# A change to a kernel

A Trainium2 kernel in Tile for eight cores. Each change is traced through the code before it is run; then its result is given, and at the end why.

## The inputs

From the reference program:

~~~python
kernel_name = 'mk_perceiver_d1_seqx_r2_023283'
~~~

The reference program's inputs, by name, type and shape, before any split over the cores:

~~~text
x: bfloat16 [64, 32, 512]
ctx_768: bfloat16 [64, 257, 384]
L0_xattn_Wq: bfloat16 [512, 1024]
L0_xattn_Wk: bfloat16 [384, 1024]
L0_xattn_Wv: bfloat16 [384, 1024]
L0_xattn_Wo: bfloat16 [1024, 512]
L0_xattn_bo: bfloat16 [512]
L0_attn_Wq: bfloat16 [512, 1024]
L0_attn_Wk: bfloat16 [512, 1024]
L0_attn_Wv: bfloat16 [512, 1024]
L0_attn_Wo: bfloat16 [1024, 512]
L0_attn_rel_bias_emb: bfloat16 [32, 16]
L0_ffn_clip_x: bfloat16 [1]
L0_ffn_clip_down: bfloat16 [1]
L0_ffn_w_gate: bfloat16 [1408, 512]
L0_ffn_w_up: bfloat16 [1408, 512]
L0_ffn_w_down: bfloat16 [512, 1408]
~~~

## The kernel

This version passes the check below.

~~~python
import math
import ml_dtypes
import numpy as np
import concourse.tile as tile
from concourse import mybir
from concourse.replica_groups import get_cc_xor_peer_info
BF = mybir.dt.bfloat16
F32 = mybir.dt.float32
AF = mybir.ActivationFunctionType
OP = mybir.AluOpType
AX = mybir.AxisListType
GROUPS = [list(range(8))]
MAGIC = 12582912.0
OFF = 1536.0
F16 = mybir.dt.float16
def input_shard_spec():
    a = ("core_a", "core_b", "hbm")
    return {
        "x": (a, None, None),
        "ctx_768": (a, None, None),
        "L0_ffn_w_gate": (a, None),
        "L0_ffn_w_up": (a, None),
        "L0_ffn_w_down": (a, None),
    }
def _bucket(rp):
    nb = 16
    out = nb if rp > 0 else 0
    n = abs(rp)
    max_exact = nb // 2
    if n < max_exact:
        return out + n
    v = max_exact + int(
        np.float32(np.log(np.float32(n) / np.float32(max_exact)))
        / np.float32(math.log(128 / max_exact))
        * np.float32(nb - max_exact)
    )
    return out + min(v, nb - 1)
def _consts():
    ident = np.eye(128, dtype=np.float32)
    p = np.arange(128)
    bsel = (p[:, None] % 32 == np.arange(32)[None, :]).astype(np.float32)
    m4 = (p[:, None] // 32 == np.arange(4)[None, :]).astype(np.float32)
    mb = (p[:, None] % 4 == np.arange(4)[None, :]).astype(np.float32)
    m16 = ((p[:, None] // 4) % 16 == np.arange(16)[None, :]).astype(np.float32)
    oh = np.zeros((128, 64), np.float32)
    for m in range(63):
        oh[_bucket(31 - m), m] = 1.0
    rep = np.zeros((128, 128), np.float32)
    rep[0:32] = (np.arange(32)[:, None] == np.arange(128)[None, :] % 32)
    return np.concatenate([ident, bsel, m4, mb, m16, oh, rep], axis=1)
def kernel(tc: tile.TileContext, ins: dict, outs: list) -> None:
    nc = tc.nc
    out = outs[0]
    V, S, T, G = nc.vector, nc.scalar, nc.tensor, nc.gpsimd
    cn = _consts()
    cd = nc.inline_tensor(cn.astype(ml_dtypes.bfloat16), name="cpack")
    cf = nc.inline_tensor(np.eye(128, dtype=np.float32), name="cident")
    NCN = cn.shape[1]
    pools = []
    def enter(p):
        v = p.__enter__()
        pools.append(p)
        return v
    W = enter(tc.sbuf_pool(name="w", bufs=1))
    K = enter(tc.sbuf_pool(name="k", bufs=2))
    D = enter(tc.tile_pool(name="d", bufs=1, space=tile.bass.MemoryType.DRAM))
    PP = enter(tc.psum_pool(name="pp", bufs=1))
    BANKS = {"s": 3, "t": 1, "u": 2, "b": 2}
    streams = {"pre": "ub", "w": "ssst", "mid": "b", "A": "b", "A2": "bbt", "B": "susus", "F": "susbsubt"}
    turn = dict.fromkeys(streams, 0)
    def pa(shape, dt=F32, name="pa", st="mid", tag=None):
        if tag is None:
            tag = streams[st][turn[st] % len(streams[st])]
            turn[st] += 1
        return PP.tile(shape, dt, tag=tag, name=name, bufs=BANKS[tag])
    pid = nc.sync.partition_id()
    wz = W.tile([128, 512], BF, name="wz", tag="wz")
    G.memset(wz[:], 0.0)
    def warm(n, w=512):
        p = pa([128, 512], name="pwarm", st="pre")
        for _ in range(n):
            T.matmul(out=p[:, 0:w], lhsT=wz[:, 0:128], rhs=wz[:, 0:w], start=True, stop=True)
    S.preload_act_table_set("exp_and_others")
    warm(13)
    early = W.tile([128, 12288], BF, name="early", tag="early")
    wq = early[:, 0:4096].rearrange("p (k c) -> p k c", k=4)
    wk = early[:, 4096:7168].rearrange("p (k c) -> p k c", k=3)
    wkT = early[:, 7168:10240].rearrange("p (j d) -> p j d", j=8)
    qT = early[:, 10240:12288].rearrange("p (j t) -> p j t", j=8)
    x_sb = W.tile([128, 2, 512], BF, name="x_sb")
    nc.sync.dma_start(out=x_sb[:], in_=ins["x"].rearrange("(n b) s d -> (b s) n d", n=2))
    cst = W.tile([128, NCN], BF, name="cst")
    nc.scalar.dma_start(out=cst[:], in_=cd[:, :])
    ident = cst[:, 0:128]
    bsel = cst[:, 128:160]
    m4 = cst[:, 160:164]
    mb = cst[:, 164:168]
    m16 = cst[:, 168:184]
    ohr = cst[:, 184:248]
    rep = cst[:, 248:376]
    def wsrc(key):
        return ins[key].rearrange("(k p) c -> p k c", p=128)
    def wload(key, kchunks, cols, name, tag=None):
        t = W.tile([128, kchunks, cols], BF, name=name, tag=tag or name)
        nc.sync.dma_start(out=t[:], in_=wsrc(key))
        return t
    nc.sync.dma_start(out=wk, in_=wsrc("L0_xattn_Wk"))
    for i in range(2):
        nc.sync.dma_start(out=wq[:, 2 * i:2 * i + 2, :], in_=wsrc("L0_xattn_Wq")[:, 2 * i:2 * i + 2, :])
    raw = W.tile([128, 2048], BF, name="raw", tag="raw")
    wr = raw[0:88, :].rearrange("p (n h) -> p n h", n=4)
    wg_r = wr[:, 0:2, :]
    wu_r = wr[:, 2:4, :]
    nc.sync.dma_start(out=wg_r, in_=ins["L0_ffn_w_gate"].rearrange("(n p) h -> p n h", p=88))
    nc.sync.dma_start(out=wu_r, in_=ins["L0_ffn_w_up"].rearrange("(n p) h -> p n h", p=88))
    ctx = ins["ctx_768"]
    ctxn = W.tile([128, 8, 2, 384], BF, name="ctxn", tag="ctxn")
    ctxl = W.tile([8, 384], BF, name="ctxl")
    nc.scalar.dma_start(out=ctxl[:], in_=ctx[:, 256, :])
    for b in range(0, 8, 2):
        nc.sync.dma_start(out=ctxn[:, b:b + 2], in_=ctx[b:b + 2, 0:256, :].rearrange("b (p k) d -> p b k d", k=2))
    wv = wload("L0_xattn_Wv", 3, 1024, "wv")
    wo = wload("L0_xattn_Wo", 8, 512, "wo", tag="wo")
    bo = W.tile([128, 512], BF, name="bo")
    nc.scalar.dma_start(out=bo[:], in_=ins["L0_xattn_bo"][:].partition_broadcast(128))
    identf = W.tile([128, 128], F32, name="identf")
    nc.scalar.dma_start(out=identf[:], in_=cf[:, :])
    clips = W.tile([128, 2], BF, name="clips")
    nc.scalar.dma_start(out=clips[:, 0:1], in_=ins["L0_ffn_clip_x"][:].partition_broadcast(128))
    nc.scalar.dma_start(out=clips[:, 1:2], in_=ins["L0_ffn_clip_down"][:].partition_broadcast(128))
    emb = W.tile([32, 16], BF, name="emb")
    nc.scalar.dma_start(out=emb[:], in_=ins["L0_attn_rel_bias_emb"][:, :])
    aq = wload("L0_attn_Wq", 4, 1024, "aq")
    ak = wload("L0_attn_Wk", 4, 1024, "ak")
    av = wload("L0_attn_Wv", 4, 1024, "av")
    ao = wload("L0_attn_Wo", 8, 512, "ao")
    wd_r = W.tile([64, 1, 1408], BF, name="wd_r", tag="x3")
    nc.sync.dma_start(out=wd_r[:, 0, :], in_=ins["L0_ffn_w_down"][:, :])
    nhalf = W.tile([128, 2], F32, name="nhalf")
    G.memset(nhalf[:], -0.5)
    offs = W.tile([128, 1], F32, name="offs")
    G.memset(offs[:], OFF)
    plm = []
    for tt in range(2):
        t = W.tile([128, 4, 32], BF, name=f"plm{tt}")
        G.memset(t[:], 0.0)
        plm.append(t)
    def ln_stats(xt, nm):
        st = K.tile([128, 6], F32, name="st" + nm, bufs=1)
        mv = K.tile([128, 2], F32, name="mv" + nm, bufs=1)
        ve = K.tile([128, 1], F32, name="ve" + nm, bufs=1)
        rs = K.tile([128, 1], F32, name="rs" + nm, bufs=1)
        V.bn_stats(out=st[:], in_=xt)
        V.bn_aggr(out=mv[:], in_=st[:])
        V.tensor_scalar_add(ve[:], mv[:, 1:2], 1e-5)
        G.tensor_tensor(out=rs[:], in0=ve[:], in1=nhalf[:, 0:1], op=OP.pow)
        return mv[:, 0:1], rs[:]
    def cp(eng, dst, src):
        if eng is S:
            S.copy(out=dst, in_=src)
        else:
            V.tensor_copy(dst, src)
    def transpose_to(dst, src, eng, st, n=4):
        p = pa([128, n, 128], BF, name="ptr", st=st)
        for k in range(n):
            T.transpose(out=p[:, k, :], in_=src[:, k * 128:(k + 1) * 128], identity=ident)
        cp(eng, dst, p[:])
    xnT = W.tile([128, 4, 256], BF, name="xnT", tag="xnT")
    for tt in range(2):
        mu, rs = ln_stats(x_sb[:, tt, :], f"a{tt}")
        xn = K.tile([128, 512], BF, name="xn", tag=f"xn{tt}", bufs=1)
        V.tensor_scalar(out=xn[:], in0=x_sb[:, tt, :], scalar1=mu, scalar2=rs, op0=OP.subtract, op1=OP.mult)
        transpose_to(xnT[:, :, tt * 128:(tt + 1) * 128], xn, (V, S)[tt], "pre")
    for j2 in range(4):
        p = pa([128, 2, 384], BF, name="pwk", st="w")
        for jj in range(2):
            j = j2 * 2 + jj
            for c in range(3):
                T.transpose(out=p[:, jj, c * 128:(c + 1) * 128], in_=wk[:, c, j * 128:(j + 1) * 128], identity=ident)
        cp(S if j2 % 2 else V, wkT[:, 2 * j2:2 * j2 + 2, :], p[:])
    def q_mm(out, j, ks):
        for k in ks:
            T.matmul(out=out, lhsT=wq[:, k, j * 128:(j + 1) * 128], rhs=xnT[:, k, :], start=(k == 0), stop=(k == 3))
    def q_cp(j0, n, src):
        if j0 % 2:
            S.mul(out=qT[:, j0:j0 + n, :], in_=src, mul=0.125)
        else:
            V.tensor_scalar_mul(qT[:, j0:j0 + n, :], src, 0.125)
    pq = [pa([128, 1, 256], name="pq", st="pre") for _ in range(4)]
    for ks in ((0, 1), (2, 3)):
        for j in range(4):
            q_mm(pq[j][:, 0, :], j, ks)
    for j in range(4):
        q_cp(j, 1, pq[j][:])
    for j0, n in ((4, 1), (5, 1), (6, 1), (7, 1)):
        p = pa([128, n, 256], name="pq", st="pre")
        for i in range(n):
            q_mm(p[:, i, :], j0 + i, range(4))
        q_cp(j0, n, p[:])
    gT = W.tile([128, 3, 8, 16, 32], BF, name="gT", tag="gT")
    def make_g(half, jqs, st, cs=(0, 1, 2)):
        for jq in jqs:
            for c in cs:
                pp = [pa([128, 4, 4, 32], name=f"pg{par}", st=st) for par in range(2)]
                for jj in range(4):
                    j = jq * 4 + jj
                    for par in range(2):
                        r = slice(par * 64, par * 64 + 64)
                        T.matmul(out=pp[par][:, jj].rearrange("p b s -> p (b s)"), lhsT=wkT[r, j, c * 128:(c + 1) * 128], rhs=qT[r, j, half * 128:(half + 1) * 128], start=True, stop=True)
                for par in range(2):
                    dst = gT[:, c, half * 4:half * 4 + 4].rearrange("p b (j q) s -> p q j b s", q=2)[:, par, jq * 4:jq * 4 + 4]
                    cp(S if par else V, dst, pp[par][:])
    ctxT = W.tile([128, 8, 3, 257], BF, name="ctxT", tag="ctxT")
    ctxlR = W.tile([128, 3, 2, 16, 4], BF, name="ctxlR")
    def ctx_last():
        pl = pa([128, 3, 8], BF, name="pctl", tag="t")
        for c in range(3):
            T.transpose(out=pl[:, c, :], in_=ctxl[:, c * 128:(c + 1) * 128], identity=ident[0:8, 0:8])
        V.tensor_copy(ctxT[:, :, :, 256].rearrange("p b c -> p c b"), pl[:])
        ctxlT = W.tile([128, 3, 8], BF, name="ctxlT")
        V.tensor_copy(ctxlT[:], pl[:])
        for c in range(3):
            G.tensor_copy(ctxlR[:, c], ctxlT[:, c].rearrange("p (t b) -> p t b", t=2).unsqueeze(2).to_broadcast((128, 2, 16, 4)))
    def ctx_t(b):
        p = pa([128, 3, 256], BF, name="pct", tag="t" if b < 1 else "b")
        for c in range(3):
            for k in range(2):
                T.transpose(out=p[:, c, k * 128:(k + 1) * 128], in_=ctxn[:, b, k, c * 128:(c + 1) * 128], identity=ident)
        cp(S if b % 2 else V, ctxT[:, b, :, 0:256], p[:])
    plast = [W.tile([128, 4, 4], BF, name=f"plast{tt}") for tt in range(2)]
    xs = {}
    def x_scores(u):
        b, g = divmod(u, 4)
        ps = pa([128, 512], name="ps", tag="s")
        for c in range(3):
            T.matmul(out=ps[:, 0:257], lhsT=gT[:, c, b, 4 * g:4 * g + 4, :].rearrange("p h s -> p (h s)"), rhs=ctxT[:, b, c, :], start=(c == 0), stop=(c == 2))
        nm = K.tile([128, 1], F32, name="nm", tag="nm", bufs=4)
        V.tensor_reduce(out=nm[:], in_=ps[:, 0:257], axis=AX.X, op=OP.max, negate=True)
        sm = K.tile([128, 1], F32, name="sm", tag="sm", bufs=4)
        P = K.tile([128, 258], BF, name="P", tag="P", bufs=5)
        xs["exp"] = S.activation(out=P[:, 0:257], in_=ps[:, 0:257], func=AF.Exp, bias=nm[:], accum_out=sm[:])
        xs[u] = (P, sm)
    def x_norm(u):
        b, g = divmod(u, 4)
        P, sm = xs[u]
        ri = K.tile([128, 1], F32, name="ri", tag="ri", bufs=4)
        V.reciprocal(ri[:], sm[:])
        G.tensor_scalar(out=P[:, 0:257], in0=P[:, 0:257], scalar1=ri[:], scalar2=1.0, op0=OP.mult, op1=OP.mult)
        G.tensor_copy(plast[b // 4][:, g:g + 1, b % 4], P[:, 256:257])
    def x_trans(u):
        b, g = divmod(u, 4)
        P = xs.pop(u)[0]
        if g == 0:
            xs["pt"] = pa([128, 2, 512], BF, name="ppt", tag="t")
        pt = xs["pt"]
        for k in range(2):
            T.transpose(out=pt[:, k, g * 128:(g + 1) * 128], in_=P[:, k * 128:(k + 1) * 128], identity=ident)
        if g == 3:
            ptS = K.tile([128, 2, 512], BF, name="ptS", tag="ptS")
            xs["cp"] = V.tensor_copy(ptS[:], pt[:])
            xs["ptS", b] = ptS
    def x_pv(b, c):
        ptS = xs["ptS", b]
        pu = pa([128, 512], name="pu", tag="u")
        for k in range(2):
            T.matmul(out=pu[:], lhsT=ctxn[:, b, k, c * 128:(c + 1) * 128], rhs=ptS[:, k, :], start=(k == 0), stop=(k == 1))
        cp(V if c == 1 else S, gT[:, c, b], pu[:].rearrange("p (h s) -> p h s", h=16))
    qq = W.tile([128, 2048], BF, name="qq", tag="qq")
    qg = qq[0:88, 0:1024].rearrange("p (n h) -> p n h", n=2)
    qu = qq[0:88, 1024:2048].rearrange("p (n h) -> p n h", n=2)
    scl = {}
    def later(f, **kw):
        with tc.issue_after(xs["cp"].ins):
            f(**kw)
    def wquant(src, q, np_, n, f, nm):
        mx = W.tile([np_, n], F32, name="mx" + nm)
        if n == 1:
            mp = W.tile([np_, 2], F32, name="mp" + nm)
            for i in range(2):
                later(V.tensor_reduce, out=mp[:, i:i + 1], in_=src[:, 0, i * f // 2:(i + 1) * f // 2], axis=AX.X, op=OP.max, apply_absolute_value=True)
            later(V.tensor_reduce, out=mx[:], in_=mp[:], axis=AX.X, op=OP.max)
        else:
            for i in range(n):
                V.tensor_reduce(out=mx[:, i:i + 1], in_=src[:, i, :], axis=AX.X, op=OP.max, apply_absolute_value=True)
        sc = W.tile([np_, n], F32, name="sc" + nm)
        V.tensor_scalar_mul(sc[:], mx[:], 1.0 / 127.0)
        iv = W.tile([np_, n], F32, name="iv" + nm)
        V.reciprocal(iv[:], sc[:])
        for i in range(n):
            for f0 in range(0, f, 512):
                w = min(512, f - f0)
                qf = K.tile([128, 512], F32, name="qf", tag="qf", bufs=2)
                G.tensor_scalar(out=qf[0:np_, 0:w], in0=src[:, i, f0:f0 + w], scalar1=iv[:, i:i + 1], scalar2=MAGIC, op0=OP.mult, op1=OP.add)
                G.tensor_scalar(out=q[:, i, f0:f0 + w], in0=qf[0:np_, 0:w], scalar1=-MAGIC, scalar2=1.0, op0=OP.add, op1=OP.mult)
        scl[nm] = sc
    mine_gu = W.tile([128, 2, 4, 176], BF, name="mine_gu")
    mine_d = W.tile([128, 11, 64], BF, name="mine_d")
    ms = D.tile([352], F32, name="ms")
    msd = D.tile([64], F32, name="msd")
    alls = D.tile([8, 352], F32, name="alls")
    alld = D.tile([8, 64], F32, name="alld")
    sflat = D.tile([2, 1408], F32, name="sflat")
    def ffn_tr():
        for a, q in ((0, qg), (1, qu)):
            p = pa([128, 4, 176], BF, name="pwg")
            for hc in range(4):
                for n in range(2):
                    T.transpose(out=p[:, hc, n * 88:(n + 1) * 88], in_=q[:, n, hc * 128:(hc + 1) * 128], identity=ident[0:88, 0:88])
            V.tensor_copy(mine_gu[:, a], p[:])
        nc.sync.dma_start(out=ms[0:176].rearrange("(n p) -> p n", p=88), in_=scl["g"][:])
        nc.sync.dma_start(out=ms[176:352].rearrange("(n p) -> p n", p=88), in_=scl["u"][:])
    ffw = {}
    def ffn_gather():
        w_gu = W.tile([128, 2, 4, 8, 176], BF, name="w_gu", tag="early")
        with tc.collective(replica_groups=GROUPS, shared_outs=[w_gu[:], alls[:]], sems=2) as cc:
            s0, s2 = cc.sems
            i2 = cc.remote_dma_broadcast_einops(alls[:].flatten(), ms[:], remote_sem=s2, repeat="R c -> S (R c)")
            i0 = cc.remote_dma_broadcast_einops(w_gu[:], mine_gu[:], remote_sem=s0, repeat="R p a h i -> S p a h R i")
            cc.wait_inc(s2, i2, acquire=[alls[:]])
            cc.wait_inc(s0, i0, acquire=[w_gu[:]])
        for a in range(2):
            nc.sync.dma_start(out=sflat[a].rearrange("(r j) -> r j", r=8), in_=alls[:, a * 176:(a + 1) * 176])
        sgu = W.tile([128, 2, 11], F32, name="sgu")
        for a in range(2):
            nc.sync.dma_start(out=sgu[:, a, :], in_=sflat[a].rearrange("(c p) -> p c", p=128))
        ffw["gu"], ffw["sgu"] = w_gu, sgu
    def ffn_down():
        qd = W.tile([64, 1, 1408], BF, name="qd", tag="ctxn")
        wquant(wd_r[:], qd, 64, 1, 1408, "d")
        p = pa([128, 11, 64], BF, name="pwd", st="A2")
        for c in range(11):
            T.transpose(out=p[:, c, :], in_=qd[:, 0, c * 128:(c + 1) * 128], identity=ident[0:64, 0:64])
        cp(S, mine_d[:], p[:])
        nc.sync.dma_start(out=msd[:].rearrange("(p n) -> p n", n=1), in_=scl["d"][:])
        w_dn = W.tile([128, 8, 11, 64], BF, name="w_dn")
        with tc.collective(replica_groups=GROUPS, shared_outs=[w_dn[:], alld[:]], sems=2) as cc:
            s1, s2 = cc.sems
            i2 = cc.remote_dma_broadcast_einops(alld[:].flatten(), msd[:], remote_sem=s2, repeat="R c -> S (R c)")
            i1 = cc.remote_dma_broadcast_einops(w_dn[:], mine_d[:], remote_sem=s1, repeat="R p c h -> S p R c h")
            ffw["sent"] = cc.last_trigger
            cc.wait_inc(s2, i2, acquire=[alld[:]])
            cc.wait_inc(s1, i1, acquire=[w_dn[:]])
        sdn = W.tile([128, 512], F32, name="sdn")
        nc.sync.dma_start(out=sdn[:], in_=alld[:].flatten().partition_broadcast(128))
        ffw["dn"], ffw["sdn"] = w_dn, sdn
    vl = W.tile([128, 16, 64], BF, name="vl")
    bias = W.tile([128, 16, 32], BF, name="bias")
    xb = W.tile([128, 2, 512], F32, name="xb", tag="xb")
    x1T = W.tile([128, 4, 256], BF, name="x1T", tag="xnT")
    mxa = W.tile([128, 2], F32, name="mxa")
    def make_vl():
        for n in range(2):
            p = pa([128, 8, 64], name="pvl")
            for c in range(3):
                T.matmul(out=p[:].rearrange("p h j -> p (h j)"), lhsT=ctxlR[:, c].rearrange("p t h b -> p (t h b)"), rhs=wv[:, c, n * 512:(n + 1) * 512], start=(c == 0), stop=(c == 2))
            V.tensor_tensor(out=vl[:, n * 8:(n + 1) * 8, :], in0=p[:], in1=m16[:, n * 8:(n + 1) * 8].unsqueeze(2).to_broadcast((128, 8, 64)), op=OP.mult)
    def make_bias():
        pb = pa([32, 32, 16], name="pbias")
        for k in range(32):
            T.matmul(out=pb[:, k, :], lhsT=ohr[0:32, 31 - k:63 - k], rhs=emb[:], start=True, stop=True)
        b32 = W.tile([32, 16, 32], BF, name="b32")
        V.tensor_copy(b32[:].rearrange("p h k -> p k h"), pb[:])
        pb2 = pa([128, 512], name="pbias2")
        T.matmul(out=pb2[:], lhsT=rep[0:32, :], rhs=b32[:].rearrange("p h k -> p (h k)"), start=True, stop=True)
        V.tensor_copy(bias[:].rearrange("p h k -> p (h k)"), pb2[:])
    x2 = xb
    x3 = W.tile([128, 2, 512], F32, name="x3", tag="x3")
    def outproj(tt):
        st = "AB"[tt]
        am = W.tile([128, 4, 4, 4], BF, name=f"am{tt}")
        for g in range(4):
            V.tensor_tensor(out=am[:, g], in0=plast[tt][:, g, :].unsqueeze(1).to_broadcast((128, 4, 4)), in1=m4.unsqueeze(2).to_broadcast((128, 4, 4)), op=OP.mult)
        r = slice(tt * 64, tt * 64 + 64)
        p = pa([128, 4, 32], name="ppl", st=st)
        T.matmul(out=p[r], lhsT=am[:].rearrange("p g h b -> p (g h b)"), rhs=bsel.unsqueeze(1).to_broadcast((128, 4, 32)), start=True, stop=True)
        V.tensor_tensor(out=plm[tt][r], in0=p[r], in1=mb[r].unsqueeze(2).to_broadcast((64, 4, 32)), op=OP.mult)
        oT = W.tile([128, 8, 128], BF, name=f"oT{tt}")
        for jq in range(2):
            p = pa([128, 4, 128], name="po", st=st)
            for jj in range(4):
                j = jq * 4 + jj
                T.matmul(out=p[:, jj, :], lhsT=vl[:, 2 * j:2 * j + 2, :].rearrange("p h j -> p (h j)"), rhs=plm[tt][:].rearrange("p b s -> p (b s)"), start=True, stop=False, skip_group_check=True)
                for c in range(3):
                    for hh in range(2):
                        h = 2 * j + hh
                        T.matmul(out=p[hh * 64:(hh + 1) * 64, jj, :].rearrange("p (b s) -> p b s", b=4), lhsT=wv[:, c, h * 64:(h + 1) * 64], rhs=gT[:, c, tt * 4:tt * 4 + 4, h, :], start=False, stop=(c == 2), skip_group_check=True)
            cp(S if jq else V, oT[:, jq * 4:jq * 4 + 4, :], p[:])
        p = pa([128, 512], name="px1", st=st)
        for j in range(8):
            T.matmul(out=p[:], lhsT=oT[:, j, :], rhs=wo[:, j, :], start=(j == 0), stop=(j == 7))
        x1 = xb[:, tt, :]
        V.tensor_tensor(out=x1, in0=p[:], in1=x1, op=OP.add)
        mu, rs = ln_stats(x1, f"b{tt}")
        xn = K.tile([128, 512], BF, name="xn", tag=f"xn{tt}", bufs=1)
        V.tensor_scalar(out=xn[:], in0=x1, scalar1=mu, scalar2=rs, op0=OP.subtract, op1=OP.mult)
        transpose_to(x1T[:, :, tt * 128:(tt + 1) * 128], xn, S, st)
    def selfattn(tt):
        st = ("A2", "B")[tt]
        qkv = W.tile([128, 3, 1024], BF, name=f"qkv{tt}", tag="qq" if tt else "raw")
        q2 = qkv[:, 0, :].rearrange("p (j t) -> p j t", j=8)
        k2 = qkv[:, 1, :].rearrange("p (j t) -> p j t", j=8)
        v2 = qkv[:, 2, :]
        ts = slice(tt * 128, (tt + 1) * 128)
        o2 = W.tile([128, 8, 128], BF, name=f"o2{tt}", tag=f"oT{tt}")
        eTs = []
        for hf in range(2):
            js = slice(hf * 4, hf * 4 + 4)
            for dst, w, e in ((q2, aq, S), (k2, ak, V)):
                p = pa([128, 4, 128], name="pqk", st=st)
                for jj in range(4):
                    j = hf * 4 + jj
                    for k in range(4):
                        T.matmul(out=p[:, jj, :], lhsT=w[:, k, j * 128:(j + 1) * 128], rhs=x1T[:, k, ts], start=(k == 0), stop=(k == 3))
                cp(e, dst[:, js, :], p[:])
            sb = K.tile([128, 4, 2, 32], F32, name="sb2", tag=f"sb{tt}{hf}", bufs=1)
            for par in range(2):
                p = pa([128, 4, 32], name="ps2", st=st)
                r = slice(par * 64, par * 64 + 64)
                for jj in range(4):
                    for bb in range(4):
                        t0 = bb * 32
                        T.matmul(out=p[bb * 32:(bb + 1) * 32, jj, :], lhsT=q2[r, hf * 4 + jj, t0:t0 + 32], rhs=k2[r, hf * 4 + jj, t0:t0 + 32], start=True, stop=True, tile_position=(par * 64, bb * 32))
                V.tensor_tensor(out=sb[:, :, par, :], in0=p[:], in1=bias[:].rearrange("p (j q) k -> p j q k", q=2)[:, js, par, :], op=OP.add)
            nm = K.tile([128, 8], F32, name="nm2", tag=f"nm2{tt}{hf}", bufs=1)
            sbv = sb[:].rearrange("p j q k -> p (j q) k")
            V.tensor_reduce(out=nm[:], in_=sbv, axis=AX.X, op=OP.max, negate=True)
            V.tensor_tensor(out=sbv, in0=sbv, in1=nm[:].unsqueeze(2).to_broadcast((128, 8, 32)), op=OP.add)
            e = K.tile([128, 8, 32], BF, name="e2", tag=f"e{tt}{hf}", bufs=1)
            xs["exp", tt, hf] = S.activation(out=e[:], in_=sbv, func=AF.Exp)
            sm = K.tile([128, 8], F32, name="sm2", tag=f"sm2{tt}{hf}", bufs=1)
            V.tensor_reduce(out=sm[:], in_=e[:], axis=AX.X, op=OP.add)
            ri = K.tile([128, 8], F32, name="ri2", tag=f"ri2{tt}{hf}", bufs=1)
            V.reciprocal(ri[:], sm[:])
            V.tensor_tensor(out=e[:], in0=e[:], in1=ri[:].unsqueeze(2).to_broadcast((128, 8, 32)), op=OP.mult)
            eT = K.tile([128, 8, 32], BF, name="eT", tag=f"eT{tt}{hf}", bufs=1)
            V.transpose(out=eT[:].rearrange("p h k -> p (h k)"), in_=e[:].rearrange("p h k -> p (h k)"))
            eTs.append(eT)
        for n in range(2):
            p = pa([128, 512], name="pv", st=st)
            for k in range(4):
                T.matmul(out=p[:], lhsT=x1T[:, k, ts], rhs=av[:, k, n * 512:(n + 1) * 512], start=(k == 0), stop=(k == 3))
            cp(S, v2[:, n * 512:(n + 1) * 512], p[:])
        for hf in range(2):
            eT = eTs[hf]
            for bb in range(4):
                r = slice(bb * 32, bb * 32 + 32)
                p = pa([128, 4, 32], name="po2", st=st)
                for hh in range(8):
                    h = hf * 8 + hh
                    T.matmul(out=p[(h % 2) * 64:(h % 2) * 64 + 64, hh // 2, :], lhsT=v2[r, h * 64:(h + 1) * 64], rhs=eT[r, hh, :], start=True, stop=True, tile_position=(bb * 32, (h % 2) * 64))
                if bb % 2 or tt == 0:
                    xs["o2", tt] = S.copy(out=o2[:, hf * 4:hf * 4 + 4, bb * 32:bb * 32 + 32], in_=p[:])
                else:
                    V.tensor_copy(o2[:, hf * 4:hf * 4 + 4, bb * 32:bb * 32 + 32], p[:])
        return o2
    def post2(tt, o2):
        st = K.tile([128, 2, 6], F32, name=f"stc{tt}", bufs=1)
        mv = K.tile([128, 2], F32, name=f"mvc{tt}", bufs=1)
        ve = K.tile([128, 1], F32, name=f"vec{tt}", bufs=1)
        rs_ = K.tile([128, 1], F32, name=f"rsc{tt}", bufs=1)
        for n in range(2):
            cs = slice(n * 256, n * 256 + 256)
            p = pa([128, 256], name="px2", st=("A2", "B")[tt])
            for j in range(8):
                xs["px2"] = T.matmul(out=p[:], lhsT=o2[:, j, :], rhs=ao[:, j, cs], start=(j == 0), stop=(j == 7))
            V.tensor_tensor(out=x2[:, tt, cs], in0=p[:], in1=x2[:, tt, cs], op=OP.add)
            V.bn_stats(out=st[:, n, :], in_=x2[:, tt, cs])
        V.bn_aggr(out=mv[:], in_=st[:].rearrange("p n s -> p (n s)"))
        V.tensor_scalar_add(ve[:], mv[:, 1:2], 1e-5)
        with tc.issue_after(ffw["sent"].ins):
            G.tensor_tensor(out=rs_[:], in0=ve[:], in1=nhalf[:, 0:1], op=OP.pow)
        mu, rs = mv[:, 0:1], rs_[:]
        V.tensor_scalar(out=x3[:, tt, :], in0=x2[:, tt, :], scalar1=mu, scalar2=None, op0=OP.subtract)
        mc = K.tile([128, 1], F32, name=f"mc{tt}", bufs=1)
        V.tensor_reduce(out=mc[:], in_=x3[:, tt, :], axis=AX.X, op=OP.max, apply_absolute_value=True)
        V.tensor_tensor(out=mxa[:, tt:tt + 1], in0=mc[:], in1=rs, op=OP.mult)
        S.activation(out=x3[:, tt, :], in_=x3[:, tt, :], func=AF.Copy, scale=rs)
    ctx_t(0)
    ctx_last()
    wquant(wg_r, qg, 88, 2, 512, "g")
    wquant(wu_r, qu, 88, 2, 512, "u")
    make_g(0, (0, 1), "pre")
    sg = W.tile([128, 2], F32, name="sg")
    sgrow = W.tile([1, 2, 128], F32, name="sgrow")
    def make_sg():
        with tc.issue_after(xs["exp"].ins), tc.issue_after(xs["cp"].ins):
            S.activation(out=sg[:], in_=clips[:], func=AF.Tanh, scale=0.5)
            V.tensor_scalar(out=sg[:], in0=sg[:], scalar1=1.0, scalar2=0.5 / 127.0, op0=OP.add, op1=OP.mult)
            V.tensor_copy(sgrow[:], sg[0:1, :].unsqueeze(2).to_broadcast((1, 2, 128)))
    def make_xb():
        for tt in range(2):
            G.tensor_tensor(out=xb[:, tt, :], in0=x_sb[:, tt, :], in1=bo[:], op=OP.add)
    extra = {
        0: [lambda: ctx_t(1)], 3: [lambda: ctx_t(2)], 5: [lambda: ctx_t(3)],
        9: [lambda: ctx_t(4)], 13: [lambda: ctx_t(5)],
        15: [ffn_tr, ffn_gather], 17: [lambda: ctx_t(6)], 21: [lambda: ctx_t(7)],
        19: [make_vl], 20: [make_bias], 22: [make_xb], 24: [lambda: outproj(0)], 26: [make_sg],
    }
    for i in range(6):
        extra.setdefault(8 + i, []).append(lambda i=i: make_g(1, (i // 3,), "mid", (i % 3,)))
    for u in range(32 + 8):
        if u < 32:
            x_scores(u)
        if 0 <= u - 1 < 32:
            x_norm(u - 1)
        if 0 <= u - 2 < 32:
            x_trans(u - 2)
        if u >= 6 and (u - 6) % 4 < 3 and (u - 6) // 4 < 8:
            x_pv((u - 6) // 4, (u - 6) % 4)
        for f in extra.get(u, ()):
            f()
    ffn_down()
    outproj(1)
    o2s = {tt: selfattn(tt) for tt in (1, 0)}
    with tc.issue_after(xs["o2", 0].ins):
        S.preload_act_table(AF.Silu)
    for tt in (1, 0):
        post2(tt, o2s[tt])
    w_gu, w_dn, sgu, sdn = ffw["gu"], ffw["dn"], ffw["sgu"], ffw["sdn"]
    def global_scale(mx, idx):
        m1 = W.tile([128, 1], F32, name=f"m1{idx}")
        V.tensor_reduce(out=m1[:], in_=mx, axis=AX.X, op=OP.max)
        pt = pa([1, 128], name="pmt", st="F")
        tr = T.transpose(out=pt[:], in_=m1[:], identity=identf[:])
        with tc.issue_after(tr.ins):
            if idx == 0:
                px3_t(0)
            warm(5 if idx else 3, 384)
        m3 = W.tile([1, 1], F32, name=f"m3{idx}")
        V.tensor_reduce(out=m3[:], in_=pt[:], axis=AX.X, op=OP.max)
        allm = W.tile([1, 8, 1], F32, name=f"allm{idx}")
        with tc.collective(replica_groups=GROUPS, shared_outs=[allm[:]], sems=1) as cc:
            (sx,) = cc.sems
            inc = cc.remote_dma_broadcast_einops(allm[:], m3[:], remote_sem=sx, repeat="R p f -> S p R f")
            cc.wait_inc(sx, inc, acquire=[allm[:]])
        pb_ = pa([128, 8], name="pmb", st="F")
        mm = T.matmul(out=pb_[:], lhsT=sgrow[:, idx, :], rhs=allm[:].rearrange("p r f -> p (r f)"), start=True, stop=True)
        with tc.issue_after(mm.ins):
            warm(4, 256) if idx else warm(6, 384)
        sc = W.tile([128, 1], F32, name=f"gsc{idx}")
        V.tensor_reduce(out=sc[:], in_=pb_[:], axis=AX.X, op=OP.max)
        iv = W.tile([128, 1], F32, name=f"giv{idx}")
        V.reciprocal(iv[:], sc[:])
        return sc, iv
    x3T = W.tile([128, 4, 256], F32, name="x3T", tag="raw")
    def px3_t(tt):
        px3 = pa([128, 4, 128], name="px3", tag="s")
        for c in range(4):
            T.transpose(out=px3[:, c, :], in_=x3[:, tt, c * 128:(c + 1) * 128], identity=identf[:])
        S.copy(out=x3T[:, :, tt * 128:(tt + 1) * 128], in_=px3[:])
    with tc.issue_after(xs["px2"].ins):
        warm(8, 512)
    px3_t(1)
    sx, ix = global_scale(mxa[:], 0)
    xqT = W.tile([128, 4, 256], BF, name="xqT", tag="xnT")
    def clamp(o, t):
        V.tensor_scalar(out=t, in0=t, scalar1=OFF + 127.0, scalar2=OFF - 128.0, op0=OP.min, op1=OP.max)
        return V.tensor_scalar(out=o, in0=t, scalar1=-OFF, scalar2=None, op0=OP.add)
    xqh = K.tile([128, 4, 256], F16, name="xqh", tag="xqh", bufs=1)
    for c in (1, 2):
        S.activation(out=xqh[:, c, :], in_=x3T[:, c, :], func=AF.Identity, scale=ix[:], bias=offs[:])
    for c in (0, 3):
        V.tensor_scalar(out=xqh[:, c, :], in0=x3T[:, c, :], scalar1=ix[:], scalar2=OFF, op0=OP.mult, op1=OP.add)
        last = clamp(xqT[:, c, :], xqh[:, c, :])
        if c == 0:
            for c in (1, 2):
                clamp(xqT[:, c, :], xqh[:, c, :])
    gc = W.tile([128, 2, 11], F32, name="gc")
    with tc.issue_after(last.ins):
        V.tensor_scalar(out=gc[:], in0=sgu[:], scalar1=sx[:], scalar2=None, op0=OP.mult)
    hT = W.tile([128, 11, 256], F32, name="hT", tag="ctxT")
    mxh = W.tile([128, 11], F32, name="mxh")
    wf = w_gu[:].rearrange("p a h r i -> p a h (r i)")
    for c in range(11):
        p = [pa([128, 256], name=f"pgu{a}", st="F") for a in range(2)]
        for a in range(2):
            for k in range(4):
                T.matmul(out=p[a][:], lhsT=wf[:, a, k, c * 128:(c + 1) * 128], rhs=xqT[:, k, :], start=(k == 0), stop=(k == 3))
        th = K.tile([128, 256], F32, name="th", tag="f1", bufs=5)
        S.activation(out=th[:], in_=p[0][:], func=AF.Silu, scale=gc[:, 0, c:c + 1])
        V.scalar_tensor_tensor(out=hT[:, c, :], in0=p[1][:], scalar=gc[:, 1, c:c + 1], in1=th[:], op0=OP.mult, op1=OP.mult)
        V.tensor_reduce(out=mxh[:, c:c + 1], in_=hT[:, c, :], axis=AX.X, op=OP.max, apply_absolute_value=True)
    sh, ih = global_scale(mxh[:], 1)
    hq = W.tile([128, 11, 256], BF, name="hq", tag="wo")
    hh = W.tile([128, 11, 256], F16, name="hh", tag="ctxn")
    for tt in range(2):
        ts = slice(tt * 128, tt * 128 + 128)
        parts = ((0, 2, V), (2, 4, S), (6, 3, V), (9, 2, G)) if tt == 0 else ((0, 6, S), (6, 3, V), (9, 2, G))
        for c0, n, eng in parts:
            h, o = hT[:, c0:c0 + n, ts], hh[:, c0:c0 + n, ts]
            if eng is S:
                S.activation(out=o, in_=h, func=AF.Identity, scale=ih[:], bias=offs[:])
            else:
                eng.tensor_scalar(out=o, in0=h, scalar1=ih[:], scalar2=OFF, op0=OP.mult, op1=OP.add)
            clamp(hq[:, c0:c0 + n, ts], o)
    every = W.tile([128, 2, 2, 8, 256], BF, name="every", tag="gT")
    NPC = 4
    ev = every[:]
    with tc.collective(replica_groups=GROUPS, shared_outs=[every[:]], sems=NPC + 1) as cc:
        for i in range(NPC):
            tt, n = divmod(i, 2)
            cs = slice(n * 256, (n + 1) * 256)
            p = pa([128, 256], name="py", tag="s")
            for c in range(11):
                T.matmul(out=p[:].rearrange("p (r h) -> p r h", r=4), lhsT=hq[:, c, tt * 128:(tt + 1) * 128], rhs=w_dn[:, n * 4:(n + 1) * 4, c, :], start=(c == 0), stop=(c == 10))
            t1 = K.tile([128, 256], F32, name="y1", tag="f1", bufs=5)
            V.scalar_tensor_tensor(out=t1[:], in0=p[:], scalar=sh[:], in1=sdn[:, cs], op0=OP.mult, op1=OP.mult)
            V.tensor_tensor(out=ev[:, tt, n, 0, :], in0=t1[:], in1=x2[:, tt, cs], op=OP.add)
        for arm in tc.SwitchCoreId([mybir.EngineType.Pool], n=256):
            rank = arm.logical % 8
            first = arm.logical - rank
            peers = {r: get_cc_xor_peer_info(first + r, r, node_id_4=arm.node_id_4) for r in range(1, 8)}
            if rank:
                to = peers[rank]
                for i in range(NPC):
                    tt, n = divmod(i, 2)
                    cc.remote_dma(ev[:, tt, n, rank, :], ev[:, tt, n, 0, :], remote_sem=cc.sems[i], local_sem=cc.sems[NPC], pid=to.peer_pid, routing_id=to.peer_routing_id, dma_engine_mask=to.peer_dma_mask)
                cc.wait_inc(cc.sems[NPC], NPC * to.peer_dma_mask.bit_count(), acquire_for_writing=[ev[:, :, :, 0, :]], block_collective=True)
            else:
                cc.wait_entry_barrier(synchronizes=[ev[:, :, :, 7, :]])
                for i in range(NPC):
                    tt, n = divmod(i, 2)
                    cc.wait_inc(cc.sems[i], sum(p.peer_dma_mask.bit_count() for p in peers.values()), acquire=[ev[:, tt, n, 1:8]])
    dst = out.rearrange("(r t b) s (n c) -> (b s) t n r c", r=8, t=2, n=2)
    for i in range(NPC):
        tt, n = divmod(i, 2)
        with tc.If(pid == 0):
            nc.sync.dma_start(out=dst[:, tt, n], in_=ev[:, tt, n])
    for p_ in reversed(pools):
        p_.__exit__(None, None, None)
~~~

## The check

Each version is built for the chip and then run in the instruction-level simulator with its race detector on. The run must end, and the outputs must be finite and agree with the reference within bounds. A version can fail by a data race, a semaphore race, a deadlock, NaN or inf, wrong values, a read of memory that it has not written, or a refusal by the build. The simulator fills memory that was never written with NaN and refuses most reads of bytes that still belong to an earlier tile. Tile gives a tile its slot at its first write; tiles of one tag take their slots in the order in which the code first writes them, while other ready work may be reordered; a deadlock over slots is found when the kernel is built.

## Change 1, to the kernel above

~~~diff
--- before.py
+++ after.py
@@ -424,14 +424,14 @@
             nm = K.tile([128, 8], F32, name="nm2", tag=f"nm2{tt}{hf}", bufs=1)
             sbv = sb[:].rearrange("p j q k -> p (j q) k")
             V.tensor_reduce(out=nm[:], in_=sbv, axis=AX.X, op=OP.max, negate=True)
-            V.tensor_tensor(out=sbv, in0=sbv, in1=nm[:].unsqueeze(2).to_broadcast((128, 8, 32)), op=OP.add)
+            G.tensor_tensor(out=sbv, in0=sbv, in1=nm[:].unsqueeze(2).to_broadcast((128, 8, 32)), op=OP.add)
             e = K.tile([128, 8, 32], BF, name="e2", tag=f"e{tt}{hf}", bufs=1)
             xs["exp", tt, hf] = S.activation(out=e[:], in_=sbv, func=AF.Exp)
             sm = K.tile([128, 8], F32, name="sm2", tag=f"sm2{tt}{hf}", bufs=1)
             V.tensor_reduce(out=sm[:], in_=e[:], axis=AX.X, op=OP.add)
             ri = K.tile([128, 8], F32, name="ri2", tag=f"ri2{tt}{hf}", bufs=1)
             V.reciprocal(ri[:], sm[:])
-            V.tensor_tensor(out=e[:], in0=e[:], in1=ri[:].unsqueeze(2).to_broadcast((128, 8, 32)), op=OP.mult)
+            G.tensor_tensor(out=e[:], in0=e[:], in1=ri[:].unsqueeze(2).to_broadcast((128, 8, 32)), op=OP.mult)
             eT = K.tile([128, 8, 32], BF, name="eT", tag=f"eT{tt}{hf}", bufs=1)
             V.transpose(out=eT[:].rearrange("p h k -> p (h k)"), in_=e[:].rearrange("p h k -> p (h k)"))
             eTs.append(eT)
@@ -442,16 +442,17 @@
             cp(S, v2[:, n * 512:(n + 1) * 512], p[:])
         for hf in range(2):
             eT = eTs[hf]
+            p = pa([128, 4, 128], name="po2", st=st)
             for bb in range(4):
                 r = slice(bb * 32, bb * 32 + 32)
-                p = pa([128, 4, 32], name="po2", st=st)
                 for hh in range(8):
                     h = hf * 8 + hh
-                    T.matmul(out=p[(h % 2) * 64:(h % 2) * 64 + 64, hh // 2, :], lhsT=v2[r, h * 64:(h + 1) * 64], rhs=eT[r, hh, :], start=True, stop=True, tile_position=(bb * 32, (h % 2) * 64))
-                if bb % 2 or tt == 0:
-                    xs["o2", tt] = S.copy(out=o2[:, hf * 4:hf * 4 + 4, bb * 32:bb * 32 + 32], in_=p[:])
-                else:
-                    V.tensor_copy(o2[:, hf * 4:hf * 4 + 4, bb * 32:bb * 32 + 32], p[:])
+                    T.matmul(out=p[(h % 2) * 64:(h % 2) * 64 + 64, hh // 2, bb * 32:bb * 32 + 32], lhsT=v2[r, h * 64:(h + 1) * 64], rhs=eT[r, hh, :], start=True, stop=True, tile_position=(bb * 32, (h % 2) * 64))
+            if tt == 0 and hf == 1:
+                V.tensor_copy(o2[:, 4:6, :], p[:, 0:2])
+                xs["o2", tt] = S.copy(out=o2[:, 6:8, :], in_=p[:, 2:4])
+            else:
+                cp(V if tt and hf else S, o2[:, hf * 4:hf * 4 + 4, :], p[:])
         return o2
     def post2(tt, o2):
         st = K.tile([128, 2, 6], F32, name=f"stc{tt}", bufs=1)
@@ -473,7 +474,10 @@
         V.tensor_scalar(out=x3[:, tt, :], in0=x2[:, tt, :], scalar1=mu, scalar2=None, op0=OP.subtract)
         mc = K.tile([128, 1], F32, name=f"mc{tt}", bufs=1)
         V.tensor_reduce(out=mc[:], in_=x3[:, tt, :], axis=AX.X, op=OP.max, apply_absolute_value=True)
-        V.tensor_tensor(out=mxa[:, tt:tt + 1], in0=mc[:], in1=rs, op=OP.mult)
+        if tt:
+            V.tensor_tensor(out=mxa[:, 1:2], in0=mc[:], in1=rs, op=OP.mult)
+        else:
+            V.scalar_tensor_tensor(out=mxa[:, 0:1], in0=mc[:], scalar=rs, in1=mxa[:, 1:2], op0=OP.mult, op1=OP.max)
         S.activation(out=x3[:, tt, :], in_=x3[:, tt, :], func=AF.Copy, scale=rs)
     ctx_t(0)
     ctx_last()
@@ -518,14 +522,17 @@
         post2(tt, o2s[tt])
     w_gu, w_dn, sgu, sdn = ffw["gu"], ffw["dn"], ffw["sgu"], ffw["sdn"]
     def global_scale(mx, idx):
-        m1 = W.tile([128, 1], F32, name=f"m1{idx}")
-        V.tensor_reduce(out=m1[:], in_=mx, axis=AX.X, op=OP.max)
+        m1 = mx
+        if idx:
+            m1 = W.tile([128, 1], F32, name="m1")
+            V.tensor_reduce(out=m1[:], in_=mx, axis=AX.X, op=OP.max)
+            m1 = m1[:]
         pt = pa([1, 128], name="pmt", st="F")
-        tr = T.transpose(out=pt[:], in_=m1[:], identity=identf[:])
+        tr = T.transpose(out=pt[:], in_=m1, identity=identf[:])
         with tc.issue_after(tr.ins):
             if idx == 0:
                 px3_t(0)
-            warm(5 if idx else 3, 384)
+            warm(6 if idx else 3, 384)
         m3 = W.tile([1, 1], F32, name=f"m3{idx}")
         V.tensor_reduce(out=m3[:], in_=pt[:], axis=AX.X, op=OP.max)
         allm = W.tile([1, 8, 1], F32, name=f"allm{idx}")
@@ -551,7 +558,7 @@
     with tc.issue_after(xs["px2"].ins):
         warm(8, 512)
     px3_t(1)
-    sx, ix = global_scale(mxa[:], 0)
+    sx, ix = global_scale(mxa[:, 0:1], 0)
     xqT = W.tile([128, 4, 256], BF, name="xqT", tag="xnT")
     def clamp(o, t):
         V.tensor_scalar(out=t, in0=t, scalar1=OFF + 127.0, scalar2=OFF - 128.0, op0=OP.min, op1=OP.max)
@@ -580,6 +587,7 @@
         S.activation(out=th[:], in_=p[0][:], func=AF.Silu, scale=gc[:, 0, c:c + 1])
         V.scalar_tensor_tensor(out=hT[:, c, :], in0=p[1][:], scalar=gc[:, 1, c:c + 1], in1=th[:], op0=OP.mult, op1=OP.mult)
         V.tensor_reduce(out=mxh[:, c:c + 1], in_=hT[:, c, :], axis=AX.X, op=OP.max, apply_absolute_value=True)
+    warm(3, 384)
     sh, ih = global_scale(mxh[:], 1)
     hq = W.tile([128, 11, 256], BF, name="hq", tag="wo")
     hh = W.tile([128, 11, 256], F16, name="hh", tag="ctxn")
~~~

### Trace

1. The hunks in order.
 - Softmax in `selfattn`: two `V.tensor_tensor` become `G.tensor_tensor`, one on `sbv` (F32, SBUF, tag `sb{tt}{hf}`) with `nm`, one on `e` (BF, SBUF) with `ri`.
 - PV in `selfattn`: four `po2` tiles [128, 4, 32] per `hf` become one [128, 4, 128] F32 tile per `hf`. The matmul output moves to columns `bb*32:bb*32+32`. The copies to `o2` become one per `hf`, or two for `tt == 0, hf == 1`.
 - `post2`: `mxa[:, 0:1]` becomes max(mc*rs, mxa[:, 1:2]) for tt=0.
 - `global_scale`: `m1` is `mx` itself for idx 0; the warm count goes from 5 to 6 for idx 1.
 - The call passes `mxa[:, 0:1]`.
 - `warm(3, 384)` is added before the second `global_scale`.

2. Pool legality of the softmax operands. `sb`, `nm`, `e` and `ri` all come from `K`, an SBUF pool, so the rule that GpSimd cannot access PSUM is kept. The `to_broadcast` operand is a zero step in the last free dim; `make_xb` and `ctx_last` already run Pool ops, the latter with a broadcast input. `e` is BF with an F32 `ri`; mixed input dtypes on Pool are converted through fp32 in the elementwise path. In place with identical patterns, each element is read before it is written. No reduction is involved, so low-precision accumulation does not arise. Legal.

3. Pool ordering. The `sb` chain is V add (PSUM plus bias), V reduce, G add, S exp, V reduce, V reciprocal, G mult, V transpose. Every pair touches tiles that Tile tracks, so semaphores are generated. Could a Pool instruction block in a cycle? Before `selfattn`, `ffn_down` puts Pool `wquant` operations and the collective triggers on the Pool queue. The call order is `ffn_down()`, `outproj(1)`, `selfattn(1)`, `selfattn(0)`, `post2`. The collective waits for `mine_d` and `msd`; `mine_d` depends on `qd`, whose tag is `ctxn`, freed by the last `x_pv`. None depends on `selfattn`. Remote data comes from peers running the same program, whose sends do not depend on `selfattn` either.
 If the scheduler put a softmax Pool op ahead of the trigger, that op waits on `q2`, `k2`, `bias` and `x1T`; these come from `outproj(1)`, whose `ln_stats` already uses Pool `pow`. Does the attention wait for something gathered? `qkv` for tt=1 uses tag `qq`, freed by the `ffn_tr` transposes of `qg` and `qu`; for tt=0 it uses `raw`, freed by `wquant` reads. Both are independent of the gather's arrival. `w_dn` and `sdn` are read only in the tail. No cycle.

4. The `issue_after(ffw["sent"].ins)` in `post2` orders the Pool `pow` after the trigger. New Pool ops in `selfattn` carry no such edge, and `post2` depends on them through `o2`. Edges run from trigger to pow and from softmax to pow, with none backwards. Closed.

5. The PSUM tile `po2`: 4*128*4 = 2048 bytes, exactly one bank, as `pqk` has. For `hf`, `bb`, `hh`: partitions `(h%2)*64` to +64, second index `hh//2` in 0..3, columns `bb*32`. `h%2 == hh%2` since `hf*8` is even. First trip (bb=0, hh=0): p[0:64, 0, 0:32]. Middle trip (bb=2, hh=5): p[64:128, 2, 64:96]. Last trip (bb=3, hh=7): p[64:128, 3, 96:128]. Together 2 halves * 4 * 4 * 32 cover all 128 x 512. No region is named twice.

6. `start=True` in a shared bank: each `first_mm` clears bits over the bank and quadrants, not data. Every matmul here is a complete group, K=32 with `start=True, stop=True`, so nothing accumulates later and cleared bits cost nothing. Values survive.

7. Row tiles are the next suspicion. `tile_position=(bb*32, (h%2)*64)` takes row tile 0, 32, 64 or 96 as `bb` runs. Before, each `bb` had its own tile, and, as two live tiles never share a bank, each row tile wrote its own bank. Now four row tiles write one bank and the same quadrants: bb=0 ends with hh=7 writing partitions 64:128 from rows 0:32, and bb=1 follows with hh=0 to partitions 0:64 and hh=1 to 64:128 from rows 32:64.
 The Trainium skill's PSUM page states that different row tiles cannot access one bank at the same time, that software must synchronise them, and that two TensorE writes from different row tiles of one tiling mode into one bank × quadrant raise `PSUM_COLLISION`, at 4 or more fp32 columns per matmul. These matmuls write 32 columns.

8. Does anything order bb=0's matmuls before bb=1's? Both are on the TensorE queue, `p` is the same tile, and their destinations are disjoint. Tile gives two TensorE instructions queue order only, and its own account of bank collisions excepts row tiles and asks for a PSUM tile per row tile. The tensor engine page says matmuls in different row groups run concurrently, starting about 4 ns apart, while completing in program order. Completion order does not prevent overlap in time. No V or S instruction lies between the `bb` groups, and the code adds no wait.

9. Does the surviving code already share a bank among row tiles? `ps2` uses `tile_position=(par*64, bb*32)` with a fresh `pa` per `par`: within one tile the row is fixed and only the column tile moves, which is allowed. `make_g` also allocates one `pp[par]` per row half. In `outproj`, the `po` matmuls contract over 128 rows. The original `po2` took a tile per `bb`. So the kernel gives row tiles separate tiles everywhere else, and the new `po2` is the sole place that mixes them.

10. The copies: `V.tensor_copy(o2[:, 4:6, :], p[:, 0:2])` and `S.copy(o2[:, 6:8, :], p[:, 2:4])` read one bank from two engines. Tile's bank tracking serialises a same-bank pair of different engines within a tensor, so this closes. The shapes [128, 2, 128] match. `xs["o2", 0]` is still set on S before the `preload_act_table` edge. For tt=1, hf=1 `cp(V, ...)`, otherwise `cp(S, ...)`; `o2` is wholly written.

11. `post2` runs tt=1 first, so `mxa[:, 1:2]` is written before the tt=0 op reads it; mc*rs max the other column equals the old reduction. `mxa[:, 0:1]` is F32 [128, 1] in SBUF, a legal transpose input giving [1, 128]. `m1 = m1[:]` keeps an AP for idx 1.

12. `warm` takes a `pre` tile (u or b) and writes zeros that nobody reads; tag turns shift no dependency, and slots of u and b free up after their last access. No cycle.

13. Weighing: numerics, Pool operands, `mxa` and slots close. The merged `po2` puts row tiles 0, 32, 64 and 96 into one bank × quadrants with only queue order between them. That holds at each `bb` boundary, four groups per `hf`, on every schedule. The forecast is a PSUM bank conflict, found as a race in the first `selfattn(1)` PV block.

Verdict before the run: it fails with a data race (chance of passing: 10 in 100).

### Result

The version failed with a data race.

~~~text
concourse.bass_interp.WorkerRaceCondition: Worker process crashed during simulation: 1 (exit code 1), 2 (exit code 1), 3 (exit code 1), 4 (exit code 1), 5 (exit code 1), 6 (exit code 1), 7 (exit code 1), 8 (exit code 1)
Worker 1 raised bass_rust.PsumBankConflict: PSUM bank conflict (core 0): PE WRITE(po2_1655) and the earlier PE WRITE(po2_1655) both use PSUM bank 5, partitions 0-31, and nothing orders them: the earlier instruction is PE instruction #1818 and engine PE is only synchronized with PE instructions through #1796. PSUM collision: two Tensor Engine matmuls from different row tiles (stationary operands at SBUF partitions 0 and 32, tiling mode 32x64) write the same PSUM bank quadrant (partitions 0-63 and 0-63) without ordering. The PE array runs different row tiles of one tiling mode concurrently; on t [cut]
Prior Instruction I-1662 :  PE Matmult out=[dt.float32@po2_1655_set+384:[[512, 64], [1, 32]]] in=[dt.bfloat16@eT_1556_set+192:[[256, 32], [1, 32]], dt.bfloat16@qkv1_1471_set+2432:[[3072, 32], [1, 64]]] start_tensor_calc=True stop_tensor_calc=True tile_size=(32, 64) tile_position=(0, 0) ldweights=False  layer=timed_kernel
Current Instruction I-1664 :  PE Matmult out=[dt.float32@po2_1655_set+32:[[512, 64], [1, 32]]] in=[dt.bfloat16@eT_1556_set+8192:[[256, 32], [1, 32]], dt.bfloat16@qkv1_1471_set+100352:[[3072, 32], [1, 64]]] start_tensor_calc=True stop_tensor_calc=True tile_size=(32, 64) tile_position=(32, 0) ldweights=False  layer=timed_kernel
Prior Instruction Traceback:
File "kernel.py", line 518, in kernel
o2s = {tt: selfattn(tt) for tt in (1, 0)}
File "kernel.py", line 450, in selfattn
T.matmul(out=p[(h % 2) * 64:(h % 2) * 64 + 64, hh // 2, bb * 32:bb * 32 + 32], lhsT=v2[r, h * 64:(h + 1) * 64], rhs=eT[r, hh, :], start=True, stop=True, tile_position=(bb * 32, (h % 2) * 64))
Current Instruction T
~~~

## Trying a fix

Steps 7 and 8 found it. `I-1662` is `bb=0, hh=6` at offset 384; `I-1664` is `bb=1, hh=0` at 32, both in `po2_1655`, bank 5, of `selfattn(1)`, `hf=0`. The repair gives each row tile its own tile, merging over `hf` instead.

~~~diff
--- before.py
+++ after.py
@@ -441,17 +441,14 @@
                 T.matmul(out=p[:], lhsT=x1T[:, k, ts], rhs=av[:, k, n * 512:(n + 1) * 512], start=(k == 0), stop=(k == 3))
             cp(S, v2[:, n * 512:(n + 1) * 512], p[:])
-        for hf in range(2):
-            eT = eTs[hf]
-            p = pa([128, 4, 128], name="po2", st=st)
-            for bb in range(4):
-                r = slice(bb * 32, bb * 32 + 32)
-                for hh in range(8):
-                    h = hf * 8 + hh
-                    T.matmul(out=p[(h % 2) * 64:(h % 2) * 64 + 64, hh // 2, bb * 32:bb * 32 + 32], lhsT=v2[r, h * 64:(h + 1) * 64], rhs=eT[r, hh, :], start=True, stop=True, tile_position=(bb * 32, (h % 2) * 64))
-            if tt == 0 and hf == 1:
-                V.tensor_copy(o2[:, 4:6, :], p[:, 0:2])
-                xs["o2", tt] = S.copy(out=o2[:, 6:8, :], in_=p[:, 2:4])
+        for bb in range(4):
+            r = slice(bb * 32, bb * 32 + 32)
+            p = pa([128, 8, 32], name="po2", st=st)
+            for h in range(16):
+                T.matmul(out=p[(h % 2) * 64:(h % 2) * 64 + 64, h // 2, :], lhsT=v2[r, h * 64:(h + 1) * 64], rhs=eTs[h // 8][r, h % 8, :], start=True, stop=True, tile_position=(bb * 32, (h % 2) * 64))
+            if tt == 0 and bb == 3:
+                V.tensor_copy(o2[:, 0:4, r], p[:, 0:4])
+                xs["o2", tt] = S.copy(out=o2[:, 4:8, r], in_=p[:, 4:8])
             else:
-                cp(V if tt and hf else S, o2[:, hf * 4:hf * 4 + 4, :], p[:])
+                cp(V if tt and bb % 2 else S, o2[:, :, r], p[:])
         return o2
     def post2(tt, o2):
~~~

Each `po2` tile now has one row tile, `bb * 32`, and 8 * 32 * 4 = 1024 bytes, inside one bank. Reusing a slot waits for the copies, which wait for its matmuls, so no bank mixes unordered row tiles. Four tiles per `tt` instead of two shift the tag turns, and the last tile is read by both V and S. Tile serialises that pair. A fault later in the kernel, hidden so far, is the main remaining risk. Chance of passing: 86 in 100.

The patched version passed the check.

The run confirms that the detector accepts `po2` with one row tile per PSUM tile; the patched version was not run on a chip. The patch cures the fault. It gives up the copy per `hf`: four tiles per `tt` instead of two, though the kernel before had eight. Each copy now also waits for both halves' `eT`. The printed code shows no other place to mend, and no other hunk was tested alone.

## Why change 1 failed

The rule, from the Trainium skill's PSUM page: different row tiles of one tiling mode may not write one bank and quadrant at the same time, even in disjoint columns, and software must order them. Before the change, each `bb` took its own `po2` tile, live tiles shared no bank, and a slot was reused only after its copy. A chip would be harmed: the skill measured `PSUM_COLLISION` at 4 or more fp32 columns, and these matmuls write 32.

The trace in hindsight. The forecast before change 1 was right, and by the real cause. Step 7 decided it, and steps 8 and 9 hold with it. One clause of step 3 is false, without effect on the verdict: `bias` comes from `make_bias`, and `q2` and `k2` are made in `selfattn` from `x1T`, so not all four come from `outproj(1)`; none of them needs a gathered buffer. Step 12's clause that tag turns shift no dependency is true of data only: a shifted turn changes which earlier tile's last use a later tile waits for. It has no effect on the verdict either. The patch touches only the `po2` block, so the Pool softmax operations (steps 2 to 4), the `mxa` maximum (step 11) and the changed `warm` calls (step 12) are in the patched version and passed with it in the simulator. It also keeps a copy of one bank split between V and S, now by `o2[:, 0:4, r]` and `o2[:, 4:8, r]`, so the kind of split that step 10 allowed has run to a pass.

To carry over. When small PSUM tiles are merged into one bank, list the `tile_position` row of every matmul that writes it: different row tiles in one bank quadrant can collide even with disjoint columns, unless something more than TensorE queue order separates them.
